# Reordering the value projections behind the query and key projections on the tensor engine, with paced issue

A Trainium2 kernel in raw Bass, reviewed for correctness before it was run.

## The reference

~~~python
import numpy as np
import jax
import jax.numpy as jnp
def _softmax(x, axis=-1):
    return jax.nn.softmax(x, axis=axis)
def _gelu(x):
    return jax.nn.gelu(x, approximate=True)
def _silu(x):
    return jax.nn.silu(x)
def _sigmoid(x):
    return jax.nn.sigmoid(x)
def _layernorm(x, axis=-1, eps=1e-05):
    m = jnp.mean(x, axis=axis, keepdims=True)
    v = jnp.var(x, axis=axis, keepdims=True)
    return (x - m) / jnp.sqrt(v + eps)
def _scatter_add(tgt, idx, src, axis=0):
    return tgt.at[idx].add(src)
def _segment_sum(src, seg, n):
    return jax.ops.segment_sum(src, seg, n)
kernel_name = 'mk_seq_postln_d1_jaxref_r8_e9314e'
def setup_inputs(seed: int=0):
    np.random.seed(seed)
    _w = jnp.asarray
    def _L0_attn_setup():
        import jax, jax.numpy as jnp
        import numpy as np
        CHUNK = 64
        HEADS = 16
        def _chunk_mask(T, cs):
            idx = jnp.arange(T)
            blk = idx // cs * cs
            qb = blk[:, None]
            kb = blk[None, :]
            masked = (qb >= kb) & (idx[None, :] - idx[:, None] - 2 * (kb - qb) >= 1)
            return masked
        key = jax.random.key(seed)
        ks = jax.random.split(key, 6)
        B, T, C = (2, 256, 128)
        w = 0.02
        return {'x': jax.random.normal(ks[0], (B, T, C), jnp.float32), 'Wq': jax.random.normal(ks[1], (C, C), jnp.float32) * w, 'bq': jnp.zeros((C,), jnp.float32), 'Wk': jax.random.normal(ks[2], (C, C), jnp.float32) * w, 'bk': jnp.zeros((C,), jnp.float32), 'Wv': jax.random.normal(ks[3], (C, C), jnp.float32) * w, 'bv': jnp.zeros((C,), jnp.float32), 'Wo': jax.random.normal(ks[4], (C, C), jnp.float32) * w, 'bo': jnp.zeros((C,), jnp.float32), 'attn_scale': jnp.full((1,), 1.0 / np.sqrt(C // HEADS), jnp.float32)}
    _L0_attn_in = _L0_attn_setup()
    def _L0_ffn_setup():
        import jax, jax.numpy as jnp
        import numpy as np
        H = 128
        I = 64
        E = 32
        TOP_K = 6
        N_GROUP = 8
        TOPK_GROUP = 4
        SCALE = 2.5
        N_SHARED = 2
        SI = I * N_SHARED
        B, S = (2, 128)
        key = jax.random.key(seed)
        ks = jax.random.split(key, 8)
        x = jax.random.normal(ks[0], (B, S, H), jnp.float32)
        gate_weight = jax.random.normal(ks[1], (E, H), jnp.float32) * 0.02
        e_score_correction_bias = jax.random.normal(ks[2], (E,), jnp.float32) * 0.01
        experts_gate_up = jax.random.normal(ks[3], (E, 2 * I, H), jnp.float32) * 0.02
        experts_down = jax.random.normal(ks[4], (E, H, I), jnp.float32) * 0.02
        shared_gate_w = jax.random.normal(ks[5], (SI, H), jnp.float32) * 0.02
        shared_up_w = jax.random.normal(ks[6], (SI, H), jnp.float32) * 0.02
        shared_down_w = jax.random.normal(ks[7], (H, SI), jnp.float32) * 0.02
        return {'x': x, 'gate_weight': gate_weight, 'e_score_correction_bias': e_score_correction_bias, 'experts_gate_up': experts_gate_up, 'experts_down': experts_down, 'shared_gate_w': shared_gate_w, 'shared_up_w': shared_up_w, 'shared_down_w': shared_down_w}
    _L0_ffn_in = _L0_ffn_setup()
    _d = {'L0_attn_x': _L0_attn_in['x'], 'L0_attn_Wq': _L0_attn_in['Wq'], 'L0_attn_bq': _L0_attn_in['bq'], 'L0_attn_Wk': _L0_attn_in['Wk'], 'L0_attn_bk': _L0_attn_in['bk'], 'L0_attn_Wv': _L0_attn_in['Wv'], 'L0_attn_bv': _L0_attn_in['bv'], 'L0_attn_Wo': _L0_attn_in['Wo'], 'L0_attn_bo': _L0_attn_in['bo'], 'L0_attn_attn_scale': _L0_attn_in['attn_scale'], 'L0_ffn_gate_weight': _L0_ffn_in['gate_weight'], 'L0_ffn_e_score_correction_bias': _L0_ffn_in['e_score_correction_bias'], 'L0_ffn_experts_gate_up': _L0_ffn_in['experts_gate_up'], 'L0_ffn_experts_down': _L0_ffn_in['experts_down'], 'L0_ffn_shared_gate_w': _L0_ffn_in['shared_gate_w'], 'L0_ffn_shared_up_w': _L0_ffn_in['shared_up_w'], 'L0_ffn_shared_down_w': _L0_ffn_in['shared_down_w']}
    _x0 = _d['L0_attn_x']
    _d['L0_attn_x'] = jax.random.normal(jax.random.fold_in(jax.random.key(seed), 1), (2, 1024, 128), dtype=_x0.dtype)
    del _x0
    return _d
def reference(L0_attn_x, L0_attn_Wq, L0_attn_bq, L0_attn_Wk, L0_attn_bk, L0_attn_Wv, L0_attn_bv, L0_attn_Wo, L0_attn_bo, L0_attn_attn_scale, L0_ffn_gate_weight, L0_ffn_e_score_correction_bias, L0_ffn_experts_gate_up, L0_ffn_experts_down, L0_ffn_shared_gate_w, L0_ffn_shared_up_w, L0_ffn_shared_down_w):
    def _L0_attn_ref(x, Wq, bq, Wk, bk, Wv, bv, Wo, bo, attn_scale):
        import jax, jax.numpy as jnp
        import numpy as np
        CHUNK = 64
        HEADS = 16
        def _chunk_mask(T, cs):
            idx = jnp.arange(T)
            blk = idx // cs * cs
            qb = blk[:, None]
            kb = blk[None, :]
            masked = (qb >= kb) & (idx[None, :] - idx[:, None] - 2 * (kb - qb) >= 1)
            return masked
        B, T, C = x.shape
        H = HEADS
        D = C // H
        q = (x @ Wq.T + bq).reshape(B, T, H, D)
        k = (x @ Wk.T + bk).reshape(B, T, H, D)
        v = (x @ Wv.T + bv).reshape(B, T, H, D)
        scores = jnp.einsum('bqhd,bkhd->bhqk', q, k) * attn_scale[0]
        mask = _chunk_mask(T, CHUNK)
        scores = jnp.where(mask[None, None], -jnp.inf, scores)
        attn = jax.nn.softmax(scores, axis=-1)
        out = jnp.einsum('bhqk,bkhd->bqhd', attn, v).reshape(B, T, C)
        return out @ Wo.T + bo
    def _L0_ffn_ref(x, gate_weight, e_score_correction_bias, experts_gate_up, experts_down, shared_gate_w, shared_up_w, shared_down_w):
        import jax, jax.numpy as jnp
        import numpy as np
        H = 128
        I = 64
        E = 32
        TOP_K = 6
        N_GROUP = 8
        TOPK_GROUP = 4
        SCALE = 2.5
        N_SHARED = 2
        SI = I * N_SHARED
        B, S = (2, 128)
        b, s, h = x.shape
        xf = x.reshape(-1, h)
        T = xf.shape[0]
        logits = xf.astype(jnp.float32) @ gate_weight.astype(jnp.float32).T
        scores = jax.nn.sigmoid(logits)
        sfc = scores + e_score_correction_bias[None, :]
        gs = E // N_GROUP
        group_scores = sfc.reshape(T, N_GROUP, gs).max(axis=-1)
        _, gidx = jax.lax.top_k(group_scores, TOPK_GROUP)
        gmask = jnp.zeros((T, N_GROUP), bool).at[jnp.arange(T)[:, None], gidx].set(True)
        smask = jnp.repeat(gmask, gs, axis=1)
        masked = jnp.where(smask, sfc, 0.0)
        _, topk_idx = jax.lax.top_k(masked, TOP_K)
        tw = jnp.take_along_axis(scores, topk_idx, axis=1)
        tw = tw / (tw.sum(-1, keepdims=True) + 1e-20)
        tw = (tw * SCALE).astype(xf.dtype)
        combine = jnp.zeros((T, E), xf.dtype).at[jnp.arange(T)[:, None], topk_idx].add(tw)
        def expert_step(acc, inp):
            gu, dn, c = inp
            g = xf @ gu[:I].T
            u = xf @ gu[I:].T
            o = jax.nn.silu(g) * u @ dn.T
            return (acc + c[:, None] * o, None)
        routed, _ = jax.lax.scan(expert_step, jnp.zeros_like(xf), (experts_gate_up, experts_down, combine.T))
        sh = jax.nn.silu(xf @ shared_gate_w.T) * (xf @ shared_up_w.T)
        shared_out = sh @ shared_down_w.T
        return (routed + shared_out).reshape(b, s, h)
    x = L0_attn_x
    x = _layernorm(x + _L0_attn_ref(x, L0_attn_Wq, L0_attn_bq, L0_attn_Wk, L0_attn_bk, L0_attn_Wv, L0_attn_bv, L0_attn_Wo, L0_attn_bo, L0_attn_attn_scale), axis=-1)
    x = _layernorm(x + _L0_ffn_ref(x, L0_ffn_gate_weight, L0_ffn_e_score_correction_bias, L0_ffn_experts_gate_up, L0_ffn_experts_down, L0_ffn_shared_gate_w, L0_ffn_shared_up_w, L0_ffn_shared_down_w), axis=-1)
    return x
_drawn_inputs = setup_inputs
def setup_inputs(seed=0):
    import zlib
    import numpy as np
    out = dict(_drawn_inputs(seed))
    spreads = {'L0_attn_bq': (0.0, 0.8),
     'L0_attn_bk': (0.0, 0.8),
     'L0_attn_bv': (0.0, 0.384),
     'L0_attn_bo': (0.0, 0.1)}
    factors = {'L0_attn_Wq': 8.0,
     'L0_attn_Wk': 8.0,
     'L0_attn_Wv': 8.0,
     'L0_ffn_gate_weight': 8.0,
     'L0_ffn_e_score_correction_bias': 8.0,
     'L0_ffn_experts_gate_up': 8.0,
     'L0_ffn_experts_down': 8.0,
     'L0_ffn_shared_gate_w': 8.0,
     'L0_ffn_shared_up_w': 8.0,
     'L0_ffn_shared_down_w': 8.0}
    for name, (base, spread) in spreads.items():
        noise = np.random.default_rng([zlib.crc32(name.encode()), seed]).standard_normal(out[name].shape)
        drawn = base * np.exp(spread * noise) if base else spread * noise
        out[name] = jnp.asarray(drawn.astype(out[name].dtype))
    for name, factor in factors.items():
        out[name] = (out[name] * factor).astype(out[name].dtype)
    return out
~~~

## The kernel before

This version passed the check below.

Parts that the change does not touch are left out, as marked.

~~~python
import concourse.bass as bass
from concourse import mybir
from concourse.alu_op_type import AluOpType as ALU
from contextlib import ExitStack
P = 128
B, T, C = 2, 1024, 128
HEADS, D = 16, 8
CHUNK = 64
E, I, TOP_K = 32, 64, 6
N_GROUP, TOPK_GROUP = 8, 4
ROUTE_SCALE = 2.5
EPS = 1e-5
BANK = 512
NTOK = B * T
NT = NTOK // P
NC = NTOK // BANK
KT = T // P
HG = 4
GPB = HEADS // HG
NG = B * GPB
STRIP = P // HG
NS = 3
NPAIR = E // 2
WIDE_G = N_GROUP + 8 - TOPK_GROUP
WIDE_E = E + 8 - TOP_K
NU = NPAIR + 1
ROWS_QK = 48
HALF_ROWS = 64
K_EXP = ROWS_QK + 3
PER_HALF = HG // 2
ONES = float.fromhex("0x1.007f000000000p+0")
PART_QT = ((3, 2, 1, 0), (6, 5, 4))
PART_KEYS = HG * KT // 2
def max_cells(part):
    units, last = [], KT - 1
    for qt in PART_QT[part]:
        n = T - P * qt
        first, second = min(n, BANK), n - min(n, BANK)
        for k0, m in ((P * qt, first), (P * qt + BANK, second)):
            if m == 2 * P:
                units.append([(j, qt, k0, m, j * m, k0 == P * qt) for j in range(2)])
            elif m > P:
                units += [[(j, qt, k0, m, 0, k0 == P * qt)] for j in range(2)]
    if part == 0:
        units.append([(j, q, P * last if q == last else P * q + BANK, P, b * 2 * P + j * P, q == last)
                      for b, q in enumerate((last, 3)) for j in range(2)])
    return units
def max_entries():
    entries, waiting = [], []
    for g in range(NG):
        for part in range(2):
            units = [("unit", g, part, cells, half_) for cells in max_cells(part) for half_ in range(2)]
            entries += units[0:TOP_AFTER] + waiting + units[TOP_AFTER:]
            waiting = [("top", g, part, None, None)]
    return entries + waiting
TOP_AFTER = 4
MAX_RING = 3
ENTRIES = max_entries()
NM = sum(2 * len(max_cells(part)) for part in range(2))
READS_THROUGH, TOPS_THROUGH = ([sum(e[0] == kind for e in ENTRIES[:k + 1]) for k in range(len(ENTRIES))]
                               for kind in ("unit", "top"))
FIRST_OF = {e[1]: k for k, e in reversed(list(enumerate(ENTRIES))) if e[0] == "unit"}
TOP_ENTRY = {(e[1], e[2]): k for k, e in enumerate(ENTRIES) if e[0] == "top"}
PART_STARTS = {next(k for k, e in enumerate(ENTRIES) if e[:3] == ("unit", g, part)) for g in range(NG) for part in range(2)}
LAST_OF = {(e[1], e[2]): k for k, e in enumerate(ENTRIES) if e[0] == "unit"}
def blocks():
    lower = [kt for pair in zip(range(KT - 1, KT // 2 - 1, -1), range(KT // 2 - 1, -1, -1)) for kt in pair]
    return [(kt, 0) for kt in lower] + [(kt, 1) for kt in range(KT - 1, KT // 2 - 1, -1)]
BLOCKS = blocks()
NB = len(BLOCKS)
LOWER = KT
QCOLS = [P * (kt + 1) - BANK if h else min(BANK, P * (kt + 1)) for kt, h in BLOCKS]
DIAGONAL = [kt // (KT // 2) == h for kt, h in BLOCKS]
NDIAG = sum(DIAGONAL)
DIAG_BEFORE = [sum(DIAGONAL[:c]) for c in range(NB)]
SLOTS = 4
def exp_units():
    return [(c, js) for c, m in enumerate(QCOLS) for js in (((0, 1),) if 2 * m <= BANK else ((0,), (1,)))]
EXPU = exp_units()
NE = len(EXPU)
EXPS_UP_TO = [sum(u[0] <= c for u in EXPU) for c in range(NB)]
PROJ_BANK = 6
TAIL_BANKS = (6, 7, 5, 4)
RAW_SLOTS = 6
QUAD = 4
CB = 4
FIRST_TAIL = ([("out", 0, t) for t in range(QUAD)] + [("turn", 0, 0), ("proj", 0, 0)]
              + [("out", 1, t) for t in range(QUAD)] + [("turn", 1, 0), ("x1T", 0, 0), ("logit", 0, 0), ("proj", 1, 0),
                                                        ("comb", 0, 0), ("x1T", 1, 0)])
LATE_AT = {2: (0, "logit", 1, 0), 6: (1, "out", 0, 0), 7: (1, "out", 0, 1), 8: (1, "out", 0, 2), 10: (1, "out", 0, 3),
           11: (0, "comb", 1, 0), 12: (1, "turn", 0, 0), 13: (1, "proj", 0, 0), 19: (1, "x1T", 0, 0),
           20: (1, "out", 1, 0), 21: (1, "logit", 0, 0), 22: (1, "out", 1, 1), 25: (1, "out", 1, 2),
           27: (1, "out", 1, 3), 29: (1, "turn", 1, 0), 30: (1, "proj", 1, 0), 31: (1, "comb", 0, 0),
           36: (1, "x1T", 1, 0), 38: (1, "logit", 1, 0), 47: (1, "comb", 1, 0)}
NORM_AT = {15: 2, 32: 3}
ROUTER_AT = {4: 1, 23: 2, 40: 3}
SLICES = ((0,), (1, 2), (3,), (4,), (5,), (6,), (7,))
PLACE = {(0, *step): (k % 2, k // 2 + 1) for k, step in enumerate(FIRST_TAIL)}
PLACE.update({step: (2 + n % 2, n // 2 + 1) for n, step in enumerate(LATE_AT.values())})
LAST = -3e38
BIAS_BEHIND = ((0, 0), (0, 2), (1, 1), (2, 1))
POOL_RANK = {"first": 0, "split": 1, "values": 2, "bias": 2, "unit": 3, "mask": 4}
BETWEEN_MASKS = [c for c in range(LOWER) if DIAGONAL[c]][:3]
def attention_order():
    ev = [(g, n) for g in range(NG) for n in range(NE)]
    mm = [(0, k) for k in range(len(ENTRIES))]
    vv = [(g, n) for g in range(NG) for n in range(NB)]
    hop, rows_latency, load = 240, 6500, 7500
    LEAD = 1.5
    t = act = dve = pool = tail_ready = 0.0
    e_done, x_done, m_done, v_done, top_done, masked = {}, {}, {}, {}, {}, {}
    copied = {(-1, 0): 0.0, (-1, 1): 0.0}
    act_todo, pe_order, act_order, masks_before = [], [], [], []
    pool_todo, pool_order, joined = [("first", 0, 0, 0.0, 750)], [], {}
    tt = [(0, n) for n in range(len(FIRST_TAIL))]
    i = {"e": 0, "m": 0, "v": 0, "t": 0}
    lag = {"out": 800, "turn": 900, "proj": 1100, "x1T": 1500, "logit": 700, "comb": 0}
    streams = {"e": ev, "m": mm, "v": vv, "t": tt}
    def run_act(until):
        nonlocal act, pool
        while act_todo:
            what, g, n, ready, cost = min(act_todo, key=lambda a: max(a[3], act))
            start = max(ready, act)
            if start > until:
                return
            act_todo.remove((what, g, n, ready, cost))
            act = start + cost
            act_order.append((what, g, n))
            {"x": x_done, "c": copied, "t": {}, "n": {}}[what][g, n] = act + hop
            if what == "x":
                c = EXPU[n][0]
                if DIAGONAL[c] and n == EXPS_UP_TO[c] - 1:
                    pool_todo.append(("mask", g, c, act + hop, 1200))
            elif what == "n":
                pool_todo.append(("split", g, n, act + hop, 1800))
    def run_pool(until):
        nonlocal pool
        while pool_todo:
            task = min(pool_todo, key=lambda a: (max(a[3], pool), POOL_RANK[a[0]]))
            what, g, n, ready, cost = task
            if max(ready, pool) > until:
                return
            pool_todo.remove(task)
            pool = max(ready, pool) + cost
            pool_order.append((what, g, n))
            if what == "split":
                top_done[g, n] = pool + hop
            elif what == "mask":
                masked[g, n] = pool + hop
                k = BETWEEN_MASKS.index(n) if n in BETWEEN_MASKS else -1
                if k == 1 and g + 1 < NG:
                    pool_todo.append(("values", g + 1, 0, pool, 750))
                if (g, k) in BIAS_BEHIND:
                    pool_todo.append(("bias", g, BIAS_BEHIND.index((g, k)), pool, 1150))
                if k >= 0 and 3 * (g - 1) + k in range(NU):
                    pool_todo.append(("unit", 3 * (g - 1) + k, 0, pool, 1150))
    def ready_e():
        k = i["e"]
        g, n = ev[k]
        c = EXPU[n][0]
        out = max(top_done.get((g, BLOCKS[c][1]), 1e18) + rows_latency, x_done.get(ev[k - 2], 1e18) if k >= 2 else 0)
        last = NB * g + c - SLOTS
        if last >= 0:
            out = max(out, v_done.get((last // NB, last % NB), 1e18) - 300)
        return out
    def ready_m():
        k = i["m"]
        kind, g, part, _, _ = ENTRIES[k]
        if k / (NM + 2) - i["e"] / NE > LEAD and i["e"] < len(ev):
            return 1e18
        out = m_done.get(k - MAX_RING, 0)
        if kind == "top":
            out = max(out, joined.get(g, 1e18) if part == 0 else m_done[LAST_OF[g, part]] + hop)
        if g >= NS:
            out = max(out, e_done.get((g - NS, NE - 1), 1e18) + load)
        return out
    def ready_v():
        g, c = vv[i["v"]]
        out = x_done.get((g, EXPS_UP_TO[c] - 1), 1e18)
        if DIAGONAL[c]:
            out = max(out, masked.get((g, c), 1e18))
        if c == 0:
            out = max(out, copied.get((g - 1, 1), 1e18))
        elif c == LOWER:
            out = max(out, copied.get((g, 0), 1e18))
        return out
    def ready_t():
        return tail_ready if i["m"] == len(mm) else 1e18
    while any(i[k] < len(s) for k, s in streams.items()):
        run_act(t)
        run_pool(t)
        ready = [(f(), rank, k) for rank, (k, f, s) in enumerate(
            (("t", ready_t, tt), ("m", ready_m, mm), ("e", ready_e, ev), ("v", ready_v, vv))) if i[k] < len(s)]
        now = [c for c in ready if c[0] <= t]
        others = [max(a[3], act) for a in act_todo] + [max(a[3], pool) for a in pool_todo]
        if not now and others and min(c[0] for c in ready) > min(others):
            run_act(min(others))
            run_pool(min(others))
            continue
        when, _, k = min(now, key=lambda c: c[1]) if now else min(ready)
        t = max(t, when)
        if k == "e":
            g, n = ev[i[k]]
            c, js = EXPU[n]
            cols = len(js) * QCOLS[c]
            t += cols / 2.4 + 150
            e_done[g, n] = t
            act_todo.append(("x", g, n, t + hop, 2 * cols / 1.2 + 150))
        elif k == "m":
            n = i[k]
            kind, g, part, cells, _ = ENTRIES[n]
            if kind == "unit":
                cols = sum(cell[3] for cell in cells)
                t += cols / 3.9 + 100 * sum(cell[5] for cell in cells)
                dve = max(dve, t + hop) + cols / 0.96 + 130
                m_done[n] = dve
                if n - 1 == LAST_OF[g, 0]:
                    dve += 150
# ... lines 219 to 257 left out
def build(nc, a, out):
    f32, bf16, f32r = mybir.dt.float32, mybir.dt.bfloat16, mybir.dt.float32r
    ACT, AX = mybir.ActivationFunctionType, mybir.AxisListType
    ctx = ExitStack()
    with ctx:
        def sb(name, shape, dt):
            return ctx.enter_context(nc.sbuf_tensor(name, shape, dt))
        def sem(name):
            return ctx.enter_context(nc.semaphore(name))
# ... lines 267 to 277 left out
        w_down = sb("w_down", [P, NU, P], f32)
        x = sb("x", [P, NT, C], f32)
        Vg = sb("Vg", [P, 2, KT, HG, STRIP], f32)
        rows_q = sb("rows_q", [P, NS, PER_HALF * T], bf16)
# ... lines 282 to 289 left out
        rec = sb("rec", [P, 2, HEADS], f32)
        stats = sb("stats", [P, NT, 6], f32)
        mv = sb("mv", [P, NT, 2], f32)
        ve, half, rstd = (sb(n, [P, NT], f32) for n in ("ve", "half", "rstd"))
        csum, cs2 = sb("csum", [P, KT], f32), sb("cs2", [P, KT], f32)
        with ExitStack() as early:
            def first(name, shape, dt):
                return early.enter_context(nc.sbuf_tensor(name, shape, dt))
            xT, V = first("xT", [P, NTOK], f32), first("V", [P, NT, C], f32)
            wq, wk, wv, bvr = (first(n, [P, C], f32) for n in ("wq", "wk", "wv", "bvr"))
            first("filler", [P, 4 * C], f32)
# ... lines 301 to 322 left out
        ps = ctx.enter_context(nc.psum_tensor("ps", [P, 8 * BANK], f32))
# ... lines 324 to 327 left out
        xT_loaded = [sem(f"xT_loaded_{n}") for n in range(NC)]
        wv_loaded = sem("wv_loaded")
        mask_consts_loaded = sem("mask_consts_loaded")
        v_consts_loaded = sem("v_consts_loaded")
# ... lines 332 to 338 left out
        split_steps = sem("split_steps")
        parts_ready = sem("parts_ready")
        parts_stored = [sem("parts_stored_0"), sem("parts_stored_1")]
        v_projected = sem("v_projected")
        v_ready = sem("v_ready")
        slot0_cleared = sem("slot0_cleared")
        slots_cleared = sem("slots_cleared")
        rows_loaded = [sem(f"rows_loaded_{n}") for n in range(NS)]
        max_rows_loaded = [[sem(f"max_rows_loaded_{part}_{n}") for n in range(NS)] for part in range(2)]
        max_scores = sem("max_scores")
# ... lines 349 to 400 left out
        MAX_BANK = 5
        VALUES = 4
# ... lines 403 to 412 left out
        ACC, BACK = 6, 7
        BACK_AT = {48: 0, 53: 1, 58: 2}
        SUM_AT = {at + 2: n for at, n in BACK_AT.items()}
        STORE_AT = {at + 9: n for at, n in SUM_AT.items() if n < NC - 2}
        ROOTS = ((2, 2 * QUAD), (3, 3 * QUAD), *((4 + n, QUAD * n) for n in range(NC)))
# ... lines 418 to 423 left out
        def load_row_tensor(eng, g, which):
            b, r = g // GPB, slice((g % GPB) * STRIP, (g % GPB + 1) * STRIP)
            s, dst = g % NS, (rows_q, rows_k)[which]
            for half_ in range(2):
# ... lines 428 to 435 left out
                for row, n, src in spans:
                    eng.dma_start(dst[at + row:at + row + n, s, :], src).then_inc(rows_loaded[s], 16)
        ROWS_ALL = 12 * 16
        MAX_ROWS_ALL = 2 * 16
# ... lines 440 to 442 left out
        def _(sp):
# ... lines 444 to 451 left out
            sp.dma_start(bk[:, :], a["bk"]).then_inc(proj_loaded, 16)
            sp.dma_start(wv[:, :], a["wvT"]).then_inc(wv_loaded, 16)
            for n in range(1, NC):
                load_chunk(n)
# ... lines 456 to 466 left out
            def store_parts(n):
                q_or_k, n4 = n % 2, n // 2
                sp.wait_ge(parts_ready, n + 1)
                half_batch = slice((n4 % 2) * BANK, (n4 % 2 + 1) * BANK)
                sp.dma_start(scr[q_or_k, n4 // 2][:, :, half_batch].rearrange("h c t -> c h t"),
# ... lines 472 to 476 left out
            load_row_tensor(sp, 0, 0)
            sp.wait_ge(rows_loaded[0], ROWS_ALL)
            for n in range(NC, 2 * NC):
                store_parts(n)
# ... lines 481 to 631 left out
        def _(act):
# ... lines 633 to 635 left out
            for n in range(2 * NC):
                act.wait_ge(proj_done, n + 1)
                if n >= 2:
                    act.wait_ge(parts_ready, n - 1)
                how = dict(scale=scale[:, 0:1], bias=bqs[:, 0:1]) if n % 2 == 0 else dict(bias=bk[:, 0:1])
                act.activation(q32[:, n % 2, :], bank(PROJ_BANK + n % 2), ACT.Identity, **how).then_inc(proj_copied, 1)
# ... lines 642 to 725 left out
        def _(dve):
            for at in (HALF_ROWS // 2, 3 * HALF_ROWS // 2):
                dve.memset(rows_k[at:at + HALF_ROWS // 2, 0, :].bitcast(f32), ONES).then_inc(slot0_cleared, 1)
            for n in range(2 * NC):
# ... lines 730 to 735 left out
                dve.tensor_tensor(parts[:, n, 2, :], r32[:, s, :], parts[:, n, 1, :],
                                  ALU.subtract).then_inc(parts_ready, 1)
            def reduce(k):
                _, g, part, cells, half_ = ENTRIES[k]
# ... lines 740 to 849 left out
                                      keep[:, tiles, :].unsqueeze(3).to_broadcast([P, per_tile, N_GROUP, per]),
                                      ALU.mult).then_inc(router_steps, 1)
                elif n == 4:
                    dve.wait_ge(router_steps, steps_before(per_tile))
                    for t in range(lo, hi):
                        dve.max(m8[:, t, :], msk[:, t, 0:E]).then_inc(router_steps, 1)
                elif n == 5:
                    dve.wait_ge(router_steps, steps_before(1))
                    dve.memset(m8[:, tiles, TOP_K:], LAST).then_inc(router_steps, 1)
                    dve.wait_ge(router_steps, steps_before(per_tile))
                    for t in range(lo, hi):
                        dve.match_replace(rest[:, t, :], m8[:, t, :], msk[:, t, :], LAST).then_inc(router_steps, 1)
                elif n == 6:
                    dve.wait_ge(router_steps, steps_before(1))
                    if b:
                        dve.wait_ge(comb_by_expert, q + 1)
                    dve.tensor_tensor(comb3[:, tiles, :], msk[:, tiles, 0:E], rest[:, tiles, 0:E], ALU.not_equal).then_inc(router_steps, 1)
                    dve.wait_ge(router_steps, steps_before(1))
                    dve.tensor_tensor(comb[:, flat], comb[:, flat], sc[:, flat], ALU.mult).then_inc(router_steps, 1)
                elif n == 7:
                    dve.wait_ge(router_steps, steps_before(1))
                    dve.tensor_reduce(csum[:, tiles], comb3[:, tiles, :], AX.X, ALU.add).then_inc(router_steps, 1)
                    dve.wait_ge(router_steps, steps_before(1))
                    dve.tensor_scalar(csum[:, tiles], csum[:, tiles], 1e-20, None, ALU.add).then_inc(router_steps, 1)
                    dve.wait_ge(router_steps, steps_before(1))
                    dve.reciprocal(cs2[:, tiles], csum[:, tiles]).then_inc(router_steps, 1)
                    dve.wait_ge(router_steps, steps_before(0))
                    dve.scalar_tensor_tensor(comb3[:, tiles, :], comb3[:, tiles, :], ROUTE_SCALE,
                                             cs2[:, tiles].unsqueeze(2).to_broadcast([P, per_tile, E]),
                                             ALU.mult, ALU.mult).then_inc(comb_ready, 1)
            def late(at):
                step = LATE_AT.get(at - 1)
                if step is not None and step[1] == "out":
                    output(step)
                elif step is not None and step[1] == "proj":
                    residual(step)
                elif step is not None and step[1] == "x1T":
                    x1_low(step)
                for first_at, n in NORM_AT.items():
                    if at == first_at:
                        statistics((n // 2, "proj", n % 2, 0))
                    elif at == first_at + 1:
                        aggregate(n, QUAD * n)
                    elif at == first_at + 3:
                        first_norm(n, n)
                for first_at, n in ROUTER_AT.items():
                    if 0 <= at - first_at < len(SLICES):
                        for part in SLICES[at - first_at]:
                            router(n, part)
            for q in range(2):
                if q == 0:
                    for t in range(QUAD):
                        output((0, "out", 0, t))
                residual((0, "proj", q, 0))
                statistics((0, "proj", q, 0))
                aggregate(q, QUAD * q)
                if q == 0:
                    for t in range(QUAD):
                        output((0, "out", 1, t))
                first_norm(q, q)
                if q == 0:
                    x1_low((0, "x1T", 0, 0))
                    for part in range(8):
                        router(0, part)
            def second_sum(n):
                dve.wait_ge(sum_by_token, n + 1)
                if n >= 2:
                    dve.wait_ge(out_stored[n % 2], 16 * (n // 2))
                dve.tensor_tensor(yy[:, n % 2, :, :], bank(BACK).rearrange("p (t c) -> p t c", c=C),
                                  x[:, QUAD * n:QUAD * (n + 1), :], ALU.add).then_inc(y_summed, 1)
            def second_norm(n, step):
                if step == 0:
                    second_sum(n)
                elif step == 1:
                    dve.wait_ge(y_summed, n + 1)
                    for t in range(QUAD * n, QUAD * (n + 1)):
                        dve.bn_stats(stats[:, t, :], yy[:, n % 2, t % QUAD, :]).then_inc(stats_ready, 1)
                elif step == 2:
                    aggregate(n, QUAD * (4 + n))
                else:
                    dve.wait_ge(rstd_ready, (4 + n) + 1)
                    for t in range(QUAD * n, QUAD * (n + 1)):
                        y = yy[:, n % 2, t % QUAD, :]
                        dve.tensor_scalar(y, y, mv[:, t, 0:1], rstd[:, t:t + 1], ALU.subtract,
                                          ALU.mult).then_inc(y_ready, 1)
            for i in range(NC * NU):
                n, u = i // NU, i % NU
                late(i)
                for first_at, m in SUM_AT.items():
                    if i - first_at in (0, 1, 2, 4):
                        second_norm(m, i - first_at)
                dve.wait_ge(silu_ready, i + 1)
                dve.wait_ge(ups_ready, i + 1)
                if i >= 2:
                    dve.wait_ge(down_done, i - 1)
                if u:
                    dve.tensor_tensor(au[:, i % 2, :], bank(2 + i % 2), sg[:, i % 2, :],
                                      ALU.mult).then_inc(gated_ready, 1)
                    dve.wait_ge(gated_ready, pairs(i + 1))
                    p = NPAIR * n + u - 1
                    dve.wait_ge(comb_rows_loaded[p % CB], 32 * (p // CB + 1))
                    dve.tensor_tensor(hh[:, i % 2, :], comb_rows[:, p % CB, :], au[:, i % 2, :],
                                      ALU.mult).then_inc(hidden_ready, 1)
                else:
                    dve.tensor_tensor(hh[:, i % 2, :], bank(2 + i % 2), sg[:, i % 2, :],
                                      ALU.mult).then_inc(hidden_ready, 1)
                if i == 1:
                    x1_low((0, "x1T", 1, 0))
            dve.wait_ge(sum_by_token, NC)
            for t in range(QUAD):
                dve.bn_stats(stats[:, NT - QUAD + t, :], bank(BACK, P, t * P)).then_inc(stats_ready, 1)
            aggregate(NC - 1, QUAD * (4 + NC - 1))
            dve.wait_ge(out_stored[(NC - 1) % 2], 16 * ((NC - 1) // 2))
            dve.wait_ge(rstd_ready, 4 + NC)
            for t in range(NT - QUAD, NT):
                dve.tensor_scalar(yy[:, (NC - 1) % 2, t % QUAD, :], bank(BACK, P, t % QUAD * P), mv[:, t, 0:1],
                                  rstd[:, t:t + 1], ALU.subtract, ALU.mult).then_inc(y_ready, 1)
        @block.tensor
        def _(pe):
            def project_values(t):
                n = t // QUAD
                mm = pe.matmul(bank(n, P, t % QUAD * P), xT[:, t * P:(t + 1) * P], wv[:, :], start=True, stop=True)
                if t % QUAD == QUAD - 1:
                    mm.then_inc(v_projected, 1)
            pe.wait_ge(wq_loaded, 16)
            for n in range(2 * NC):
                if n == 1:
                    pe.wait_ge(proj_loaded, 64)
                if n % 2 == 0:
                    pe.wait_ge(xT_loaded[n // 2], 16)
                if n >= 2:
                    pe.wait_ge(proj_copied, 2 * (n - 1))
                n4 = n // 2
                pe.matmul(bank(PROJ_BANK + n % 2), (wq, wk)[n % 2][:, :], xT[:, n4 * BANK:(n4 + 1) * BANK],
                          start=True, stop=True).then_inc(proj_done, 1)
                if n == 1:
                    pe.wait_ge(wv_loaded, 16)
                if n >= 1:
                    project_values(2 * n - 2)
                    project_values(2 * n - 1)
            project_values(NT - 2)
            project_values(NT - 1)
            def max_entry(k):
                kind, g, part, cells, half_ = ENTRIES[k]
                s = g % NS
                if k >= MAX_RING:
                    wait_max_bank(pe, k - MAX_RING)
                if kind == "top":
                    if g == 0:
                        pe.wait_ge(v_consts_loaded, 16 * 2)
                    if part == 0:
                        pe.wait_ge(max_joined, g + 1)
                    else:
                        pe.wait_ge(max_read, READS_THROUGH[LAST_OF[g, part]])
                    pe.transpose(bank(max_bank(k), P)[0:PART_KEYS, :], maxima_of(part)[0],
                                 ident[:, :]).then_inc(tops_ready, 1)
                    return
                if k == FIRST_OF[g]:
                    pe.wait_ge(rows_loaded[s], ROWS_ALL * (g // NS + 1))
                    if g == 0:
                        pe.wait_ge(mask_consts_loaded, 16 * 4)
                        pe.wait_ge(proj_copied, 4 * NC)
                r0 = half_ * HALF_ROWS
                for j, qt, k0, m, at, first in cells:
                    q = rows_q[r0:r0 + ROWS_QK, s, j * T + qt * P:j * T + (qt + 1) * P]
                    mm = pe.matmul(bank(max_bank(k), m, at), q,
                                   rows_k[r0:r0 + ROWS_QK, s, j * T + k0:j * T + k0 + m],
                                   start=True, stop=not first, tile_position=(r0, 0))
                    for piece, cols in ((0, CHUNK), (1, P)) if first else ():
                        mm = pe.matmul(bank(max_bank(k), cols, at), ident_of[piece][r0:r0 + HALF_ROWS, :],
                                       mask_of[piece][r0:r0 + HALF_ROWS, 0:cols], start=False, stop=piece == 1,
                                       tile_position=(r0, 0))
                mm.then_inc(max_scores, 1)
            def exp_unit(g, n):
                s = g % NS
                c, js = EXPU[n]
                (kt, upper), cols = BLOCKS[c], QCOLS[c]
                if n == 0 or c == LOWER and n == EXPS_UP_TO[c - 1]:
                    pe.wait_ge(max_rows_loaded[upper][s], MAX_ROWS_ALL * (g // NS + 1))
                if g == 0 and n < 2:
                    pe.wait_ge(v_ready, 2 * n + 2)
                if NE * g + n >= 2:
                    pe.wait_ge(exps_ready, NE * g + n - 1)
                for a_, j in enumerate(js):
                    for half_ in range(2):
                        r = slice(half_ * HALF_ROWS, half_ * HALF_ROWS + K_EXP)
                        q0 = j * T + upper * BANK
                        mm = pe.matmul(bank((n % 2) * 2 + half_, cols, a_ * cols),
                                       rows_k[r, s, j * T + kt * P:j * T + (kt + 1) * P],
                                       rows_q[r, s, q0:q0 + cols],
                                       start=True, stop=True, tile_position=(half_ * HALF_ROWS, 0))
                mm.then_inc(exp_scores, 1)
            def values(g, c):
                (kt, upper), cols = BLOCKS[c], QCOLS[c]
                if c == 0:
                    pe.wait_ge(values_ready, g + 1)
                    if g >= 1:
                        pe.wait_ge(output_copied[1], g)
                elif c == LOWER:
                    pe.wait_ge(output_copied[0], g + 1)
                pe.wait_ge(exps_ready, NE * g + EXPS_UP_TO[c])
                if DIAGONAL[c]:
                    pe.wait_ge(squares_masked, 2 * (NDIAG * g + DIAG_BEFORE[c] + 1))
                for j in range(HG):
                    mm = pe.matmul(bank(VALUES, cols)[STRIP * j:STRIP * (j + 1), :],
                                   Vg[:, g % 2, kt, j, :], probs[:, c % SLOTS, j, 0:cols],
                                   start=c in (0, LOWER), stop=c in (LOWER - 1, NB - 1),
                                   tile_position=(0, STRIP * j), skip_group_check=True)
                mm.then_inc(values_used, 1)
            def tail_step(step):
                b, kind, q, i = step
                n, (done, count, dst) = 2 * b + q, place(step)
                if count > 1:
                    pe.wait_ge(done, count - 1)
                elif b == 0 and kind == "out":
                    pe.wait_ge(max_read, NM * NG)
                    pe.wait_ge(tops_copied, 2 * NG)
                else:
                    pe.wait_ge(output_copied[1], NG)
                if kind == "out":
                    if q == 0 and i == 0:
                        for h in range(2):
                            pe.wait_ge(output_copied[h], GPB * (b + 1))
                    t = QUAD * q + i
                    for g in range(GPB):
                        mm = pe.transpose(dst[:, g * P:(g + 1) * P], oT[:, b * GPB + g, t * P:(t + 1) * P],
                                          ident[:, :])
                    mm.then_inc(out_by_token, 1)
                elif kind == "turn":
                    wait_step(pe, (b, "out", q, QUAD - 1))
                    wait_step(pe, (b, "out", q, QUAD - 2))
                    for t in range(QUAD):
                        mm = pe.transpose(dst[:, t * P:(t + 1) * P], att[:, t * C:(t + 1) * C], ident[:, :])
                    mm.then_inc(out_by_channel, 1)
                elif kind == "proj":
                    wait_step(pe, (b, "turn", q, 0))
                    for t in range(QUAD):
                        mm = pe.matmul(dst[:, t * P:(t + 1) * P], attT[:, t * P:(t + 1) * P], wo[:, :],
                                       start=True, stop=True)
                    mm.then_inc(projected, 1)
                elif kind == "x1T":
                    pe.wait_ge(x1_normed, QUAD * (n + 1))
                    for t in range(QUAD):
                        mm = pe.transpose(dst[:, t * P:(t + 1) * P], x[:, QUAD * n + t, :], ident[:, :])
                    mm.then_inc(x1_by_channel, 1)
                elif kind == "logit":
                    wait_step(pe, (b, "x1T", q, 0))
                    pe.wait_ge(gate_split, 2)
                    for t in range(QUAD):
                        cols = slice((QUAD * n + t) * P, (QUAD * n + t + 1) * P)
                        o = dst[:, t * E:(t + 1) * E]
                        pe.matmul(o, x1hi[:, cols], gate_hi[:, :], start=True, stop=False)
                        pe.matmul(o, x1hi[:, cols], gate_lo[:, :], start=False, stop=False)
                        mm = pe.matmul(o, x1lo[:, cols], gate_hi[:, :], start=False, stop=True)
                    mm.then_inc(logits_ready, 1)
                else:
                    pe.wait_ge(comb_ready, n + 1)
                    for t in range(QUAD):
                        mm = pe.transpose(dst[0:E, t * P:(t + 1) * P], comb3[:, QUAD * q + t, :], ident[:, :])
                    mm.then_inc(comb_by_expert, 1)
            def up(i, halves=(0, 1)):
                n, u = i // NU, i % NU
                cols = slice(n * BANK, (n + 1) * BANK)
                for half_ in halves:
                    dst, ready = ((bank(i % 2), gates_ready), (bank(2 + i % 2), ups_ready))[half_]
                    if i >= 2 and half_ == 0:
                        pe.wait_ge(silu_ready, i - 1)
                    if i >= 2 and half_ == 1:
                        wait_read(pe, i - 2)
                    w = slice(half_ * P, (half_ + 1) * P)
                    pe.matmul(dst, w_hi[:, u, w], x1hi[:, cols], start=True, stop=False)
                    pe.matmul(dst, w_hi[:, u, w], x1lo[:, cols], start=False, stop=False)
                    pe.matmul(dst, w_lo[:, u, w], x1hi[:, cols], start=False, stop=True).then_inc(ready, 1)
            for kind, g, n in pe_order:
                if kind == "e":
                    exp_unit(g, n)
                elif kind == "m":
# ... lines 1127 to 1159 left out
            def residual_first():
                pe.wait_ge(y_summed, NC - 1)
                pe.wait_ge(x1_normed, NT)
                pe.matmul(bank(BACK), ident[:, :], x[:, NT - QUAD:NT, :].rearrange("p t c -> p (t c)"),
                          start=True, stop=True)
            def add_sum():
# ... lines 1166 to 1184 left out
def kernel(**inputs):
# ... lines 1186 to 1216 left out
    for name, array in arrays.items():
        array = np.ascontiguousarray(array)
        feeds[f"in_{name}"] = array
        a[name] = nc.dram_tensor(f"in_{name}", array.shape, mb.dt.from_np(array.dtype), kind="ExternalInput").ap()
    a["scratch"] = nc.dram_tensor("scratch", (2, B, 3, C, T), mb.dt.bfloat16).ap()
    a["weights"] = nc.dram_tensor("weights", (E, NTOK), mb.dt.float32).ap()
    out = nc.dram_tensor("out", (NTOK, C), mb.dt.float32, kind="ExternalOutput").ap()
# ... lines 1224 to 1227 left out
~~~

## The change

The eight query/key projections go out first and back to back, so that their split into bf16 parts, their stores and the row loads for the first head group start as early as possible. The sixteen value projections, which are needed later, then fill the tensor engine's wait for those rows. They are spread out by waits on `parts_ready` (6, 7, 8) and on a third of `rows_loaded[0]`, so the array keeps working until the first max scores can begin.

~~~diff
--- before.py
+++ after.py
@@ -79,8 +79,9 @@
 EXPU = exp_units()
 NE = len(EXPU)
 EXPS_UP_TO = [sum(u[0] <= c for u in EXPU) for c in range(NB)]
 PROJ_BANK = 6
+VALUES_AT_PARTS, VALUES_AT_ROWS = {4: 6, 7: 7, 10: 8}, 13
 TAIL_BANKS = (6, 7, 5, 4)
 RAW_SLOTS = 6
 QUAD = 4
 CB = 4
@@ -981,15 +982,15 @@
                     pe.wait_ge(proj_copied, 2 * (n - 1))
                 n4 = n // 2
                 pe.matmul(bank(PROJ_BANK + n % 2), (wq, wk)[n % 2][:, :], xT[:, n4 * BANK:(n4 + 1) * BANK],
                           start=True, stop=True).then_inc(proj_done, 1)
-                if n == 1:
-                    pe.wait_ge(wv_loaded, 16)
-                if n >= 1:
-                    project_values(2 * n - 2)
-                    project_values(2 * n - 1)
-            project_values(NT - 2)
-            project_values(NT - 1)
+            pe.wait_ge(wv_loaded, 16)
+            for t in range(NT):
+                if t in VALUES_AT_PARTS:
+                    pe.wait_ge(parts_ready, VALUES_AT_PARTS[t])
+                if t == VALUES_AT_ROWS:
+                    pe.wait_ge(rows_loaded[0], ROWS_ALL // 3)
+                project_values(t)
             def max_entry(k):
                 kind, g, part, cells, half_ = ENTRIES[k]
                 s = g % NS
                 if k >= MAX_RING:
~~~

## The check

The check is the build for the chip, then a run in the instruction-level simulator with its race detector on. The run must end, and the outputs must be finite and agree with the reference within bounds. The ways it can end:

A. it passes
B. a data race: two accesses to the same memory (SBUF, PSUM or DRAM) that nothing orders, a PSUM bank conflict among them
C. a semaphore race: a wait that different increments can meet, or an increment or clear that is not ordered with a wait and can change what the wait sees
D. deadlock or hang: instructions wait on each other for ever, whether the build finds the cycle, the simulator stops, or the run times out
E. NaN or inf turns up in an output or on the way
F. wrong values: finite, but they differ from the reference by more than the check allows
G. a read of memory that was never written or still holds another tile's data, or an access out of bounds
H. the build refuses the kernel: no space, an operand or instruction that the hardware rules do not allow, or a check of the builder such as low-precision accumulation
I. the chip stops the program with an error

## The review, before the run

**Least trusted: `pe.wait_ge(rows_loaded[0], ROWS_ALL // 3)`.**
- `ROWS_ALL` is `12 * 16` = 192, so this wait is for 64.
- The increments come from `eng.dma_start(dst[...], src).then_inc(rows_loaded[s], 16)`. With twelve DMAs in total, that is six for the query tensor and six for the key tensor.
- SP issues `load_row_tensor(sp, 0, 0)` and then waits for all 192. Six of the twelve must therefore come from code outside the lines shown, probably another queue.
- No completion wait is visible between the six DMAs of one `load_row_tensor` call.
- Any four of the twelve can therefore bring the count to 64, and so can partial completions of more than four. The Trainium skill's DMA page says that transfers in flight on one semaphore fill each other's counts, so an intermediate value does not identify what has landed.
- The wait protects no data. `project_values` reads only `xT` and `wv`, and the first max entry still waits for the full `ROWS_ALL * (g // NS + 1)`. On silicon it would be harmless pacing.
- A detector that checks semaphores by themselves still sees a wait that different increments can meet.
- Every other DMA wait whose count can be checked here takes a whole batch: `ROWS_ALL`, `MAX_ROWS_ALL`, one `xT_loaded` semaphore per chunk, and separate `wq_loaded` and `wv_loaded`. This is the only visible wait at a fraction of a batch.

**`parts_ready` waits of 6, 7 and 8.** Only the vector engine's loop over `2 * NC` = 8 trips increments this semaphore, once per trip and in order. Each value names one increment, and 8 is reached. This is safe.

**Deadlock over the projections.**
- Projection n waits for `proj_copied` 2(n-1).
- ACT's trip n needs `proj_done` n+1 and `parts_ready` n-1.
- The parts loop feeds that count, and nothing visible in this chain needs a value projection. All eight projections can retire, and `parts_ready` then reaches 8.
- The remaining doubt is the hidden lines. A wait on `v_projected` early in the ACT or vector loop would now close a cycle, because the first value increment comes after projection 7. The six hidden vector lines fit the split steps alone.

**Deadlock over the rows.** The group 0 loads need the first four part stores and the cleared slot. SP's six DMAs alone give 96, which exceeds 64, so this wait can be met even if the key loads come later. No visible line makes the row loads depend on `v_projected`.

**PSUM banks.** Query/key projections use banks 6 and 7, and values use banks 0 to 3. `v_projected` is incremented at t = 3, 7, 11 and 15, still four times, each after a bank's last tile. Pacing inside a bank exposes no partial bank to a reader that waits on that count. The first exp units still wait for `v_ready` 2 and 4 before reusing banks 0 to 3. The first max entry still waits for `proj_copied` 4·NC = 16.

**Inputs.** All four `xT_loaded` waits now precede the value loop, and `wv_loaded` is waited for once before it. Coverage is t = 0 to 15, each once.

**Lifetime of `xT` and `wv`.** Their space is reused later. The values now finish later relative to `proj_done`, so an overlay guarded only by `proj_done` would race. Max entries, and everything that depends on them, still follow the values in tensor-engine order. The risk is small.

**Numerics, shapes and build.** Operands, flags and output slices of every matmul are unchanged. Each value tile is a single `start=True, stop=True` matmul. No new allocation is made, and 64 is a multiple of 16.

Chances: A 27%, B 4%, C 58%, D 7%, E 1%, F 1%, G 1%, H 1%, I 0%.

Forecast: C.

## The result

The version failed with a semaphore race.

~~~text
SemaphoreRace: PE (I-3615) waits for semaphore $135 rows_loaded_0 >= 64, which can be met by SP (I-78) (incremented it to 16), SP (I-79) (incremented it to 32), Activation (I-1171) (incremented it to 48), SP (I-80) (incremented it to 64) and also by Activation (I-1173) (incremented it to 112), SP (I-82) (incremented it to 128), Activation (I-1174) (incremented it to 144), SP (I-83) (incremented it to 160): on hardware the wait may pass after either.
~~~

## The repair

A later version passed the same check. Against the failing version:

~~~diff
--- before.py
+++ after.py
@@ -74,19 +74,19 @@
 NDIAG = sum(DIAGONAL)
 DIAG_BEFORE = [sum(DIAGONAL[:c]) for c in range(NB)]
 SLOTS = 4
 def exp_units():
     return [(c, js) for c, m in enumerate(QCOLS) for js in (((0, 1),) if 2 * m <= BANK else ((0,), (1,)))]
 EXPU = exp_units()
 NE = len(EXPU)
 EXPS_UP_TO = [sum(u[0] <= c for u in EXPU) for c in range(NB)]
 PROJ_BANK = 6
-VALUES_AT_PARTS, VALUES_AT_ROWS = {4: 6, 7: 7, 10: 8}, 13
+VALUES_AT_PARTS = {3: 6, 6: 7, 9: 8}
 TAIL_BANKS = (6, 7, 5, 4)
 RAW_SLOTS = 6
 QUAD = 4
 CB = 4
 FIRST_TAIL = ([("out", 0, t) for t in range(QUAD)] + [("turn", 0, 0), ("proj", 0, 0)]
               + [("out", 1, t) for t in range(QUAD)] + [("turn", 1, 0), ("x1T", 0, 0), ("logit", 0, 0), ("proj", 1, 0),
                                                         ("comb", 0, 0), ("x1T", 1, 0)])
 LATE_AT = {2: (0, "logit", 1, 0), 6: (1, "out", 0, 0), 7: (1, "out", 0, 1), 8: (1, "out", 0, 2), 10: (1, "out", 0, 3),
            11: (0, "comb", 1, 0), 12: (1, "turn", 0, 0), 13: (1, "proj", 0, 0), 19: (1, "x1T", 0, 0),
@@ -981,20 +981,18 @@
                 if n >= 2:
                     pe.wait_ge(proj_copied, 2 * (n - 1))
                 n4 = n // 2
                 pe.matmul(bank(PROJ_BANK + n % 2), (wq, wk)[n % 2][:, :], xT[:, n4 * BANK:(n4 + 1) * BANK],
                           start=True, stop=True).then_inc(proj_done, 1)
             pe.wait_ge(wv_loaded, 16)
             for t in range(NT):
                 if t in VALUES_AT_PARTS:
                     pe.wait_ge(parts_ready, VALUES_AT_PARTS[t])
-                if t == VALUES_AT_ROWS:
-                    pe.wait_ge(rows_loaded[0], ROWS_ALL // 3)
                 project_values(t)
             def max_entry(k):
                 kind, g, part, cells, half_ = ENTRIES[k]
                 s = g % NS
                 if k >= MAX_RING:
                     wait_max_bank(pe, k - MAX_RING)
                 if kind == "top":
                     if g == 0:
                         pe.wait_ge(v_consts_loaded, 16 * 2)
~~~

## Which parts matter

Each of these was run through the same check:

- only the part of the repair at lines 990 to 991 (from `if t == VALUES_AT_ROWS:`) of the failing version: passed the check

## Why

**The lines.** The cause is the pair `if t == VALUES_AT_ROWS:` and `pe.wait_ge(rows_loaded[0], ROWS_ALL // 3)`. `ROWS_ALL` is `12 * 16` = 192, so the wait is for 64.

**Who increments.** Every row DMA of group 0 increments the same semaphore: `eng.dma_start(dst[at + row:at + row + n, s, :], src).then_inc(rows_loaded[s], 16)`. A full load is 192 / 16 = 12 such DMAs. The message shows that they come from two queues, SP and Activation. Within one `load_row_tensor` call, no line shown waits for one DMA before issuing the next.

**How the message arises.** In the simulated run the count climbed 16, 32, 48, 64 through SP I-78, SP I-79, Activation I-1171 and SP I-80. The value 64 therefore meant those four DMAs in that run only.

Other DMAs on the same semaphore were not ordered behind the wait. The message names Activation I-1173 and I-1174 and SP I-82 and I-83, which brought the count to 112, 144, 128 and 160. Had some of these landed earlier, a different four would have made 64. The checker's words are "on hardware the wait may pass after either".

**Why the neighbouring waits are sound.** The first max entry waits for `ROWS_ALL * (g // NS + 1)`, which is 192 for group 0. SP also waits for `ROWS_ALL`. The twelve DMAs reach that value only when all of them have landed. The `parts_ready` waits for 6, 7 and 8 are pacing waits too, but one engine increments that semaphore once per trip. Each value names one increment.

**The repair.** The later version deletes the two lines, and deleting them alone passed the check. That decides the cause. The new table `{3: 6, 6: 7, 9: 8}` has nothing to do with the fault: the partial run kept `{4: 6, 7: 7, 10: 8}` and passed. In that run `VALUES_AT_ROWS` was left defined but unused.

**Cure or silence.** The deletion is a cure. The ambiguous wait is gone, and nothing relied on it. `project_values` reads `xT` and `wv`, which have their own waits. In the code shown, the rows are first read in the max entries, behind the full wait. What is lost is the pacing at t = 13, and its effect on time is not shown.

**Not settled.** The increments that brought the count to 80, 96, 176 and 192 do not appear in the message, and nothing shown says why. A wait for the full `ROWS_ALL` at t = 13 would name all twelve DMAs and might also pass, but it is not run. It would hold the last three value tiles until every row had landed.

## On a chip

On the chip the wait could pass after a different set of row DMAs from run to run, so the pacing would vary, but no wrong data follows because, in the code shown, the rows are read only after the full `ROWS_ALL` wait. The harmlessness rests on the code. That 64 does not say which DMAs landed rests on the Trainium skill's DMA page, which says that transfers sharing a semaphore fill each other's count.

## The review in hindsight

The review forecast C and named the exact line. The deciding step was "Any four of the twelve can therefore bring the count to 64", reached by setting `ROWS_ALL // 3` = 64 against twelve increments of 16 with no visible wait between the DMAs.

It then separated two questions that are easily merged. The wait "protects no data", yet a detector that checks semaphores by themselves would still refuse it. Stopping at the first point would have led to a forecast of a pass.

Its inference that six of the twelve increments come from other code, probably another queue, fits the message, which names three Activation instructions; the count of six is not shown there. Its clearing of the `parts_ready` waits, as one increment per trip in order, was borne out by the partial run, which kept them and passed. No real flaw shows in the part that decided the forecast.

## What to carry to other kernels

When a wait is added only for pacing, check it as strictly as a data wait: list every increment of its semaphore and ask whether exactly one set can reach the value. A wait for part of a batch of DMAs that are in flight together on one semaphore fails this. A wait for the whole batch names all of them, as long as no other DMA on that semaphore can be in flight before the wait has passed. A counter that one engine raises in order, once per trip, served as a pacing signal here and passed the check.
